# A change to a kernel

A Trainium2 kernel in raw Bass. Each change is traced through the code before it is run; then its result is given, and at the end why.

## The inputs

From the reference program:

~~~python
kernel_name = 'mk_adj_preln_d2_adj_r2_5cc257'
~~~

The reference program's inputs, by name, type and shape:

~~~text
x: float32 [128, 128, 384]
adj: float32 [128, 128, 128]
L0_gnn_Wq: float32 [384, 384]
L0_gnn_bq: float32 [384]
L0_gnn_Wk: float32 [384, 384]
L0_gnn_bk: float32 [384]
L0_gnn_Wv: float32 [384, 384]
L0_gnn_bv: float32 [384]
L0_gnn_beta: float32 []
L1_gnn_Wq: float32 [384, 384]
L1_gnn_Wk: float32 [384, 384]
L1_gnn_Wv: float32 [384, 384]
L1_gnn_bv: float32 [384]
L1_gnn_Wo: float32 [384, 384]
L1_gnn_bo: float32 [384]
~~~

## The kernel

This version passes the check below. Parts that the changes do not touch are left out, as marked.

~~~python
from contextlib import ExitStack
from itertools import count
import concourse.bass as bass
from concourse import mybir
F32 = mybir.dt.float32
F16 = mybir.dt.float16
ALU = mybir.AluOpType
ACT = mybir.ActivationFunctionType
AX = mybir.AxisListType
GRAPHS, NODES, DIM, HEADS = 128, 128, 384, 12
HEAD = DIM // HEADS
P = 128
KC = DIM // P
HC = P // HEAD
GROUP = 4
GROUPS = GRAPHS // GROUP
UNITS = 2 * GROUPS
TOK = GROUP * NODES
SLOTS = GROUP * KC
# ... lines 20 to 22 left out
WEIGHTS = 7
W_SCALE = 256.0
# ... lines 25 to 27 left out
MASKED = -9000000000000000.0
HUGE = 3.0e38
SCALE = (float(HEAD) ** -0.5, float(DIM) ** -0.5)
SCORE0 = QK0_SCALE * QK0_SCALE / SCALE[0]
# ... lines 32 to 39 left out
MATMULS = 3 * KC
# ... lines 41 to 44 left out
SPLIT_AT = (2, 0)
TURN_H_AT = (3, 1)
SCORES_AT = 4
INVERSE_AT = (2, 0)
WEIGH_AT = (2, 3)
TURN_INV_AT = (2, 3)
INV_T_AT = (2, 2)
O_T_AT = (3, 0)
O_NORM_AT = (3, 2)
O_HI_AT = (4, 0)
O_LO_AT = (3, 1)
TURN_ROWS_AT = (3, 4)
O_ROWS_AT = (4, 0)
X_MID_AT = (4, 1)
OUT_AT = (5, 1)
# ... lines 60 to 82 stand in the diff
        if self.project is None:
            return []
        first = sum(sum(c) for c in self.counts()[:s]) + sum(self.counts()[s][:r])
        return [divmod(m, MATMULS) for m in range(first, first + self.counts()[s][r])]
# ... lines 87 to 121 stand in the diff
    for p in before()[first:]:
# ... lines 123 to 129 stand in the diff
def some(value):
    return not isinstance(value, int) or value > 0
def unit_of_chunk(p, s):
    if s < 0:
        return p.tail, s + SLOTS
    if s >= SLOTS:
        return p.look, s - SLOTS
    return p.attend, s
def finished(p, s, place, at):
    u, c = unit_of_chunk(p, s - at[0])
    if u is None or place != at[1] or c % KC != KC - 1:
        return None, 0
    return u, c // KC
def normed_in(p, s, place, at):
# ... lines 144 to 149 stand in the diff
    return u is not None and u.layer == layer
def build(nc, x, adj, w0q, b0q, w0k, b0k, w0v, b0v, beta, w1q, w1k, w1v, b1v, w1o, b1o, out):
    weights = (w0q, w0k, w0v, w1q, w1k, w1v, w1o)
    w_scale = (QK0_SCALE, QK0_SCALE, W_SCALE, W_SCALE, W_SCALE, W_SCALE, W_SCALE)
    with ExitStack() as ctx:
        def sb(name, shape, dt=F32):
            return ctx.enter_context(nc.sbuf_tensor(name, shape, dt))
        def sem(name):
            return ctx.enter_context(nc.semaphore(name))
        w_hi = [sb(f"w_hi{m}", [P, KC, DIM], F16) for m in range(WEIGHTS)]
        w_lo = [sb(f"w_lo{m}", [P, KC, DIM], F16) for m in range(WEIGHTS)]
        ident = sb("ident", [P, P])
        minus_half = sb("minus_half", [P, 1])
        carrier_p = sb("carrier_p", [P, CARRIERS])
        carrier_v = sb("carrier_v", [P, CARRIERS])
        carried_p, carried_v = count(), count()
        beta_raw = sb("beta_raw", [P, 1])
        beta_cols = sb("beta_cols", [P, 1])
        b_raw = [sb(f"b_raw{t}", [P, KC]) for t in range(2)]
        b_cols = [sb(f"b_cols{t}", [P, KC]) for t in range(2)]
        bv_rows = [sb(f"bv_rows{m}", [P, DIM]) for m in range(2)]
        bo_rows = sb("bo_rows", [P, DIM])
# ... lines 172 to 181 stand in the diff
        shift_var = sb("shift_var", [P, 2, 2])
        rstd = sb("rstd", [P, 2])
        centred = [sb(f"centred{b}", [P, DIM]) for b in range(2)]
        h_rows32 = sb("h_rows32", [P, DIM])
        h_rows = [sb(f"h_rows{b}", [P, 2, DIM], F16) for b in range(2)]
        h = [sb(f"h{b}", [P, 2, KC, TOK], F16) for b in range(2)]
        part_hi = [sb(f"part_hi{t}", [P, KC, TOK], F16) for t in range(2)]
        part_lo = [sb(f"part_lo{t}", [P, KC, TOK], F16) for t in range(2)]
        stacked = [[sb(f"stack{t}{b}", [P, KC, HC, TOK], F16) for b in range(2)] for t in range(2)]
        v32 = [sb(f"v32{b}", [P, GROUP, DIM]) for b in range(2)]
        neg = [sb(f"neg{b}", [P, HC, NODES]) for b in range(2)]
        neg_max = sb("neg_max", [P, 2, HEADS])
        pair_sum = sb("pair_sum", [P, HC, NODES // 2])
        four_sum = [sb(f"four_sum{b}", [P, HEADS, NODES // 4]) for b in range(2)]
        row_sum = sb("row_sum", [P, HEADS])
        off_zero = sb("off_zero", [P, HEADS])
        live = sb("live", [P, HEADS])
        probs = [sb(f"probs{b}", [P, HC, NODES]) for b in range(2)]
        total = sb("total", [P, 2, HEADS])
        probs_t = [sb(f"probs_t{b}", [P, HEADS, NODES]) for b in range(2)]
# ... lines 202 to 210 left out
        result = [sb(f"result{b}", [P, DIM]) for b in range(GROUP)]
# ... lines 212 to 217 left out
        post_bank = bank("post_bank")
        inv_bank = bank("inv_bank")
        consts_in = sem("consts_in")
        weight_in = [sem(f"weight_in{m}") for m in range(WEIGHTS)]
# ... lines 222 to 226 left out
        w_lo_ready = sem("w_lo_ready")
        x_norm_in = sem("x_norm_in")
        x_res_in = sem("x_res_in")
        adj0_in = sem("adj0_in")
        adj1_in = sem("adj1_in")
        mask_ready = sem("mask_ready")
# ... lines 233 to 237 left out
        centred_ready = sem("centred_ready")
# ... lines 239 to 248 left out
        neg_ready = sem("neg_ready")
        pair_sum_done = sem("pair_sum_done")
# ... lines 251 to 258 left out
        o_taken = sem("o_taken")
# ... lines 260 to 264 left out
        o_rows_ready = sem("o_rows_ready")
        o_norm_ready = sem("o_norm_ready")
# ... lines 267 to 269 left out
        result_ready = sem("result_ready")
        x_mid_ready = sem("x_mid_ready")
        x_mid_bo_ready = sem("x_mid_bo_ready")
        stored = [sem(f"stored{b}") for b in range(GROUP)]
        def staging(m):
            whole = stacked[m % 2][m // 2 % 2][:, :, :, :].rearrange("p c h t -> p (c h t)").bitcast(F32)
            at = (m // 4) * KC * DIM
            return whole[:, at:at + KC * DIM].rearrange("p (c n) -> p c n", c=KC)
        x_groups = x.rearrange("(g b) n d -> g n b d", b=GROUP)
        adj_groups = adj.rearrange("(g b) q k -> g q b k", b=GROUP)
        block = ctx.enter_context(nc.Block())
        @block.sync
        def _(sp):
            sp.dma_start(x_norm[:, :, :], x_groups[0]).then_inc(x_norm_in, 16)
            for m, w in enumerate(weights):
                sp.dma_start(staging(m), w.rearrange("(c p) n -> p c n", p=P)).then_inc(weight_in[m], 16)
                if m == 2:
                    sp.dma_start(b_raw[0][:, :], b0q.rearrange("(c p) -> p c", p=P),
                                 allow_slow_non_contiguous=True).then_inc(consts_in, 16)
                    sp.dma_start(b_raw[1][:, :], b0k.rearrange("(c p) -> p c", p=P),
                                 allow_slow_non_contiguous=True).then_inc(consts_in, 16)
                    sp.dma_start(beta_raw[:, :], beta[0].partition_broadcast(P)).then_inc(consts_in, 16)
                    sp.dma_start(bv_rows[0][:, :], b0v.partition_broadcast(P)).then_inc(consts_in, 16)
                    sp.dma_start(bv_rows[1][:, :], b1v.partition_broadcast(P)).then_inc(consts_in, 16)
# ... lines 294 to 302 stand in the diff
                for r in ((0, 2), (0, 1))[t]:
                    sp.dma_start(stacked[t][u.parity][HEAD * r:HEAD * (r + 1), c, :, :],
                                 part_hi[t][:, c, :]).then_inc(stack_in[c][u.parity], 16)
                r = (1, 2)[t]
                sp.wait_ge(part_lo_ready, u.n * QK_JOBS + (j + 1))
                sp.dma_start(stacked[t][u.parity][HEAD * r:HEAD * (r + 1), c, :, :],
                             part_lo[t][:, c, :]).then_inc(stack_in[c][u.parity], 16)
            def phase(p):
                for s in range(SLOTS):
                    if s == 0 and p.attend is not None and p.attend.layer == 0:
                        g = p.attend.group
                        if not isinstance(g, int) or g + 1 < GROUPS:
                            sp.wait_ge(bias_ready, g + 1)
# ... lines 316 to 324 stand in the diff
                    for place in range(2):
                        u, b = finished(p, s, place, STORE_AT)
                        if of_layer(u, b, 1):
                            sp.wait_ge(result_ready, u.group * GROUP + (b + 1))
                            sp.dma_start(out[u.group * GROUP + b, :, :], result[b][:, :]).then_inc(stored[b], 16)
                        u, b = normed_in(p, s, place, TURN_H_AT)
                        if u is not None:
                            sp.wait_ge(h_rows_ready, u.n * GROUP + (b + 1))
                            if b == 0 and some(u.n * JOBS - JOBS):
                                sp.wait_ge(job_done, u.n * JOBS - JOBS)
                            sp.sem_inc(h_turning, 1)
                            sp.dma_start_transpose(
                                h[u.parity][:, :, :, P * b:P * (b + 1)].rearrange("p l c t -> p (l c) t"),
                                h_rows[b % 2][:, :, :].rearrange("p l d -> p (l d)")).then_inc(h_in[b % 2], 16)
                    for place in (1, 2):
                        for j in p.jobs_due(LOW_AT, s, place):
                            if j < QK_JOBS:
                                stack(p.project, j)
                    if s == 6 and p.tail is not None and p.tail.layer == 0:
                        g = p.tail.group
                        if not isinstance(g, int) or g + 1 < GROUPS:
                            sp.wait_ge(x_mid_ready, g * GROUP + GROUP)
                            sp.dma_start(x_res[:, :, :], x_groups[g + 1]).then_inc(x_res_in, 16)
                    if s == 10 and p.norm is not None and p.norm.layer == 0:
                        g = p.norm.group
# ... lines 350 to 358 stand in the diff
        @block.gpsimd
        def _(pool):
            def carry():
                at = next(carried_p) % CARRIERS
                pool.tensor_tensor(carrier_p[:, at:at + 1], minus_half[:, :], minus_half[:, :], ALU.add)
            pool.memset(ident[:, :], 0.0).then_inc(ident_zero, 1)
            pool.memset(minus_half[:, :], -0.5).then_inc(half_ready, 1)
            pool.wait_ge(ident_zero, 1)
            pool.affine_select(out=ident[:, :], in_=ident[:, :], compare_op=ALU.not_equal, fill=1.0, base=0,
                               pattern=[[-1, P]], channel_multiplier=1).then_inc(ident_ready, 1)
            pool.wait_ge(half_ready, 1)
            def split(u, b):
                n = u.n * GROUP + b
                pool.wait_ge(shift_ready, n + 1)
                pool.tensor_tensor(rstd[:, b % 2:b % 2 + 1], shift_var[:, b % 2, 1:2], minus_half[:, :],
                                   ALU.pow).then_inc(rstd_done, 1)
                pool.wait_ge(rstd_done, n + 1)
                pool.wait_ge(centred_ready, n + 1)
                if some(n):
                    pool.wait_ge(h_rows_ready, n)
                if some((u.n * 2 + b // 2) * 16):
# ... lines 380 to 388 left out
            def sum_scores(u, c):
                n = u.group * SLOTS + (c + 1)
                b, first = c // KC, c % KC * HC
                pool.wait_ge(neg_ready, chunk(u, c))
                if some(n - 1):
                    pool.wait_ge(four_sum_done, n - 1)
                pool.tensor_tensor(pair_sum[:, :, :], neg[c % 2][:, :, 0:NODES // 2], neg[c % 2][:, :, NODES // 2:NODES],
                                   ALU.add).then_inc(pair_sum_done, 1)
                if c % KC == 0 and some(u.group * GROUP + (b - 1)):
                    pool.wait_ge(row_sum_done, u.group * GROUP + (b - 1))
                pool.wait_ge(pair_sum_done, n)
                pool.tensor_tensor(four_sum[b % 2][:, first:first + HC, :], pair_sum[:, :, 0:NODES // 4],
                                   pair_sum[:, :, NODES // 4:NODES // 2], ALU.add).then_inc(four_sum_done, 1)
            def add_rows(u, b):
                pool.wait_ge(x_res_in, u.group * 16 + 16)
# ... lines 404 to 418 stand in the diff
                        sum_scores(p.attend, s)
                    for place in range(3):
                        u, b = finished(p, s, place, X_MID_AT)
                        if of_layer(u, b, 0):
                            add_rows(u, b)
                        u, b = finished(p, s, place, O_LO_AT)
                        if of_layer(u, b, 1):
                            pool.wait_ge(o_hi_ready, u.group * GROUP + (b + 1))
                            pool.tensor_tensor(o_lo[:, :, :], o_norm[:, :, :], o_hi[:, :, :],
                                               ALU.subtract).then_inc(o_lo_ready, 1)
                        u, b = normed_in(p, s, place, SPLIT_AT)
# ... lines 430 to 436 stand in the diff
            def high_weights(first, last):
                for m in range(first, last):
                    act.wait_ge(weight_in[m], 16)
                    act.activation(w_hi[m][:, :, :], staging(m), ACT.Copy, scale=w_scale[m]).then_inc(w_hi_ready, 1)
            def exponentials(u, c):
                n = chunk(u, c)
                act.wait_ge(neg_ready, n)
                if some(n - 2):
                    act.wait_ge(probs_turned, n - 2)
                b, first = c // KC % 2, c % KC * HC
                for h in range(HC):
                    last = act.activation(probs[c % 2][:, h, :], neg[c % 2][:, h, :], ACT.Exp,
                                          bias=neg_max[:, b, first + h:first + h + 1], scale=-1.0,
                                          accum_out=total[:, b, first + h:first + h + 1])
                last.then_inc(exp_done, 1)
            def high_part(u, j):
# ... lines 453 to 455 left out
                if t == 0 and some((u.half + u.parity) * STACK_DMAS * 16):
                    act.wait_ge(stack_in[c][1 - u.parity], (u.half + u.parity) * STACK_DMAS * 16)
                if u.layer == 0:
                    last = act.activation(part_hi[t][:, c, :], job_bank[j % 2][:, :], ACT.Identity,
                                          scale=1.0, bias=b_cols[t][:, c:c + 1])
                else:
                    scale = (SCALE[1] if t == 0 else 1.0) / W_SCALE
                    last = act.activation(part_hi[t][:, c, :], job_bank[j % 2][:, :], ACT.Copy, scale=scale)
                last.then_inc(part_hi_ready, 1)
            def copy_turned(u, c):
                act.wait_ge(probs_turned, chunk(u, c))
                b, first = c // KC, c % KC * HC
                if first == 0 and some(u.n * GROUP + b - 1):
# ... lines 469 to 471 left out
            def copy_inverse(u, b):
                act.wait_ge(inv_turned, u.group * GROUP + (b + 1))
                if some(u.group * GROUP + b):
                    act.wait_ge(o_norm_ready, u.group * GROUP + b)
                act.activation(inv_t[:, :, :].rearrange("p c q -> p (c q)"), inv_bank[:, 0:DIM],
                               ACT.Copy).then_inc(inv_t_ready, 1)
            def high_o(u, b):
                act.wait_ge(o_norm_ready, u.group * GROUP + (b + 1))
                if some(u.group * GROUP + b):
                    act.wait_ge(out_done, u.group * GROUP + b)
                act.activation(o_hi[:, :, :], o_norm[:, :, :], ACT.Copy).then_inc(o_hi_ready, 1)
            def centre(u, b):
                n = u.n * GROUP + b
                source = x_norm if u.layer == 0 else x_mid
                act.wait_ge(shift_ready, n + 1)
                if some(n - 1):
                    act.wait_ge(h_rows_ready, n - 1)
                act.activation(centred[b % 2][:, :], source[:, b, :], ACT.Relu,
                               bias=shift_var[:, b % 2, 0:1]).then_inc(centred_ready, 1)
            def phase(p):
                for s in range(SLOTS):
                    for place in range(4):
                        if place == 1 and p.attend is not None:
                            exponentials(p.attend, s)
                        u, c = unit_of_chunk(p, s - 1)
                        if place == 2 and u is not None:
                            copy_turned(u, c)
                        u, b = finished(p, s, place, INV_T_AT)
                        if of_layer(u, b, 1):
                            copy_inverse(u, b)
                        u, b = finished(p, s, place, O_HI_AT)
                        if of_layer(u, b, 1):
                            high_o(u, b)
                        u, b = normed_in(p, s, place, CENTRE_AT)
                        if u is not None:
                            centre(u, b)
# ... lines 508 to 516 stand in the diff
        def _(dve):
            def carry():
                at = next(carried_v) % CARRIERS
                dve.memset(carrier_v[:, at:at + 1], 0.0)
            def low_weights(first, last):
                for m in range(first, last):
                    dve.wait_ge(w_hi_ready, m + 1)
                    dve.scalar_tensor_tensor(w_lo[m][:, :, :], staging(m), w_scale[m], w_hi[m][:, :, :],
                                             ALU.mult, ALU.subtract).then_inc(w_lo_ready, 1)
            def biased_scores(u, c):
                n = chunk(u, c)
                b, first = c // KC, c % KC * HC
                if c % KC == 0 and u.layer == 0:
                    dve.wait_ge(bias_ready, u.group + 1)
                if c == 0 and u.layer == 1:
                    dve.wait_ge(adj1_in, u.group * 16 + 16)
                dve.wait_ge(scores_done, n)
                if some(n - 2):
# ... lines 535 to 556 stand in the diff
                source = x_norm if u.layer == 0 else x_mid
                if u.layer == 0:
                    dve.wait_ge(x_norm_in, u.group * 16 + 16)
                else:
                    dve.wait_ge(x_mid_ready, u.group * GROUP + (b + 1))
                dve.bn_stats(stats[:, :], source[:, b, :]).then_inc(stats_done, 1)
            def norm_moments(u, b):
                n = u.n * GROUP + b
                dve.wait_ge(stats_done, n + 1)
                carry()
                dve.bn_aggr(moments[:, :], stats[:, :]).then_inc(moments_done, 1)
                if some(n - 1):
                    dve.wait_ge(h_rows_ready, n - 1)
                dve.wait_ge(moments_done, n + 1)
                dve.tensor_scalar(shift_var[:, b % 2, 0:1], moments[:, 0:1], -1.0, None, ALU.mult)
                dve.tensor_scalar(shift_var[:, b % 2, 1:2], moments[:, 1:2], EPS, None,
                                  ALU.add).then_inc(shift_ready, 1)
            def inverse_sums(u, b):
                dve.wait_ge(exp_done, chunk(u, b * KC + KC - 1))
                n = u.group * GROUP + (b + 1)
                if u.layer == 0:
# ... lines 578 to 580 left out
                dve.wait_ge(four_sum_done, u.group * SLOTS + (b * KC + KC))
                dve.tensor_reduce(row_sum[:, :], four_sum[b % 2][:, :, :], AX.X, ALU.add).then_inc(row_sum_done, 1)
# ... lines 583 to 588 left out
                if some(n - 1):
# ... lines 590 to 594 left out
            def low_part(u, j):
                t, c = j % 2, j // 2
                dve.wait_ge(part_hi_ready, u.n * QK_JOBS + (j + 1))
                if u.layer == 0:
                    last = dve.scalar_tensor_tensor(part_lo[t][:, c, :], job_bank[j % 2][:, :],
                                                    b_cols[t][:, c:c + 1], part_hi[t][:, c, :],
                                                    ALU.add, ALU.subtract)
                else:
                    scale = (SCALE[1] if t == 0 else 1.0) / W_SCALE
                    last = dve.scalar_tensor_tensor(part_lo[t][:, c, :], job_bank[j % 2][:, :], scale,
                                                    part_hi[t][:, c, :], ALU.mult, ALU.subtract)
                last.then_inc(part_lo_ready, 1)
            def take_v(u, b):
                dve.wait_ge(job_done, u.n * JOBS + (QK_JOBS + b + 1))
                if some(u.n * GROUP - GROUP):
                    dve.wait_ge(pv_done, u.n * GROUP - GROUP)
                dve.scalar_tensor_tensor(v32[u.parity][:, b, :], job_bank[b % 2][:, 0:DIM], 1.0 / W_SCALE,
                                         bv_rows[u.layer][:, :], ALU.mult, ALU.add).then_inc(v_ready, 1)
            def take_o(u, b):
                dve.wait_ge(pv_done, u.n * GROUP + (b + 1))
                if some(u.group * GROUP + b):
                    dve.wait_ge(o_turned, u.group * GROUP + b)
                dve.tensor_copy(o_t[:, :, :].rearrange("p c q -> p (c q)"), o_bank[:, 0:DIM]).then_inc(o_taken, 1)
            def norm_o(u, b):
                dve.wait_ge(pv_done, u.n * GROUP + (b + 1))
                dve.wait_ge(inv_t_ready, u.group * GROUP + (b + 1))
                if some(u.group * GROUP + b):
                    dve.wait_ge(o_lo_ready, u.group * GROUP + b)
                dve.tensor_tensor(o_norm[:, :, :].rearrange("p c q -> p (c q)"), o_bank[:, 0:DIM],
                                  inv_t[:, :, :].rearrange("p c q -> p (c q)"), ALU.mult).then_inc(o_norm_ready, 1)
            def make_result(u, b):
                dve.wait_ge(out_done, u.group * GROUP + (b + 1))
# ... lines 627 to 633 stand in the diff
                if some(u.group * GROUP + b):
                    dve.wait_ge(x_mid_ready, u.group * GROUP + b)
                dve.tensor_tensor(o_rows[:, :, :], post_bank[:, 0:DIM].rearrange("p (h d) -> p h d", h=HEADS),
                                  inv0[:, b % 2, :].unsqueeze(2).to_broadcast([P, HEADS, HEAD]),
                                  ALU.mult).then_inc(o_rows_ready, 1)
            def phase(p):
                bias_slot = SLOTS - 1 if p.attend is not None else 7
                for s in range(SLOTS + 1):
                    for place in range(3):
                        if s == SLOTS:
                            for j in p.jobs_due(LOW_AT, s, place):
                                take_v(p.project, j - QK_JOBS)
                            continue
                        u, c = unit_of_chunk(p, s + 1)
                        if place == 1 and u is not None:
                            biased_scores(u, c)
                        u, b = finished(p, s, place, O_T_AT)
                        if of_layer(u, b, 0):
                            take_o(u, b)
                        u, b = finished(p, s, place, O_NORM_AT)
                        if of_layer(u, b, 1):
                            norm_o(u, b)
                        for j in p.jobs_due(LOW_AT, s, place):
                            if j < QK_JOBS:
                                low_part(p.project, j)
# ... lines 659 to 665 stand in the diff
                        u, b = finished(p, s, place, O_ROWS_AT)
                        if of_layer(u, b, 0):
                            make_rows(u, b)
                        u, b = normed_in(p, s, place, MOMENTS_AT)
                        if u is not None:
                            norm_moments(u, b)
                        u, b = finished(p, s, place, INVERSE_AT)
                        if u is not None:
                            inverse_sums(u, b)
# ... lines 675 to 687 stand in the diff
        def _(pe):
            pe.wait_ge(ident_ready, 1)
            def project(u, j, m):
                c, n = m // 3, m % 3
                if j == 0 and m == 0:
                    pe.wait_ge(h_in[0], u.n * 32 + 32)
                    pe.wait_ge(h_in[1], u.n * 32 + 32)
                if m == 0:
                    if j < 2:
                        if some(u.n * GROUP - GROUP + (3 + j)):
                            pe.wait_ge(v_ready, u.n * GROUP - GROUP + (3 + j))
                    elif j < QK_JOBS + 2:
                        pe.wait_ge(part_lo_ready, u.n * QK_JOBS + (j - 1))
                    else:
                        pe.wait_ge(v_ready, u.n * GROUP + (j - QK_JOBS - 1))
                hi, lo = h[u.parity][:, 0, :, :], h[u.parity][:, 1, :, :]
                if j < QK_JOBS:
                    w = u.layer * 3 + j % 2
# ... lines 706 to 709 left out
                else:
                    w = u.layer * 3 + 2
# ... lines 712 to 714 left out
                    to = job_bank[j % 2][:, 0:DIM]
                last = pe.matmul(to, stationary, moving, start=(m == 0), stop=(m == MATMULS - 1))
                if m == MATMULS - 1:
                    last.then_inc(job_done, 1)
            def scores(u, c):
                n = chunk(u, c)
                if c < KC:
                    pe.wait_ge(stack_in[c][u.parity], u.half * STACK_DMAS * 16 + STACK_DMAS * 16)
                if some(n - 2):
                    pe.wait_ge(neg_ready, n - 2)
                nodes = slice(P * (c // KC), P * (c // KC + 1))
                q, k = stacked[0][u.parity], stacked[1][u.parity]
                for h in range(HC):
                    last = pe.matmul(score_bank[c % 2][:, P * h:P * (h + 1)], q[0:3 * HEAD, c % KC, h, nodes],
                                     k[0:3 * HEAD, c % KC, h, nodes], start=True, stop=True)
                last.then_inc(scores_done, 1)
            def turn_probs(u, c):
                n = chunk(u, c)
                pe.wait_ge(exp_done, n)
                if some(n - 1):
                    pe.wait_ge(probs_t_ready, n - 1)
                for h in range(HC):
                    last = pe.transpose(pt_bank[:, P * h:P * (h + 1)], probs[c % 2][:, h, :], ident[:, :])
                last.then_inc(probs_turned, 1)
# ... lines 739 to 763 stand in the diff
            def turn_inverse(u, b):
                pe.wait_ge(inv_wide_ready, u.group * GROUP + (b + 1))
                if some(u.group * GROUP + b):
                    pe.wait_ge(inv_t_ready, u.group * GROUP + b)
                for c in range(KC):
                    last = pe.transpose(inv_bank[:, P * c:P * (c + 1)],
                                        inv_wide[:, HC * c:HC * (c + 1), :].rearrange("p h d -> p (h d)"),
                                        ident[:, :])
# ... lines 772 to 781 stand in the diff
                    pe.matmul(post_bank[:, 0:DIM], o_hi[:, c, :], w_lo[6][:, c, :], start=False, stop=False)
                pe.wait_ge(o_lo_ready, n)
                for c in range(KC):
                    last = pe.matmul(post_bank[:, 0:DIM], o_lo[:, c, :], w_hi[6][:, c, :], start=False,
                                     stop=(c == KC - 1))
                last.then_inc(out_done, 1)
            def phase(p):
                for s in range(SLOTS):
                    for place in range(5):
                        u, c = unit_of_chunk(p, s + 2)
                        if place == SCORES_AT and u is not None:
                            scores(u, c)
                        u, b = finished(p, s, place, TURN_ROWS_AT)
                        if of_layer(u, b, 0):
                            turn_rows(u, b)
                        u, b = finished(p, s, place, WEIGH_AT)
                        if u is not None:
# ... lines 799 to 805 left out
                        if place in (0, 2, 3):
                            for j, m in p.part(s, (0, 2, 3).index(place)):
                                project(p.project, j, m)
                        u, c = unit_of_chunk(p, s - 1)
                        if place == 1 and u is not None:
                            turn_probs(u, c)
            phase(before()[0])
            pe.wait_ge(w_lo_ready, 3)
            phase(before()[1])
            pe.wait_ge(w_lo_ready, WEIGHTS)
# ... lines 816 to 820 left out
def kernel(**inputs):
# ... lines 822 to 835 left out
    args.append(nc.dram_tensor("out_x", (GRAPHS, NODES, DIM), F32, kind="ExternalOutput").ap())
# ... lines 837 to 839 left out
~~~

## The check

Each version is built for the chip and then run in the instruction-level simulator with its race detector on. The run must end, and the outputs must be finite and agree with the reference within bounds. A version can fail by a data race, a semaphore race, a deadlock, NaN or inf, wrong values, a read of memory that it has not written, or a refusal by the build. The simulator fills memory that was never written with NaN and refuses most reads of bytes that still belong to an earlier tile. The race detector takes semaphore waits and drains, with what follows from them, as order. Queue order serves between TensorE's matmuls and transposes, except in the row-tile case below; on another engine it does not order a compute instruction's write after an earlier compute instruction's read, whatever the distance. It also counts as data races, when nothing orders them, two engines on one PSUM bank and 32-partition quadrant, reads included; two matmuls from different row tiles of one tiling mode into one bank and quadrant; and two Pool instructions in which different Q7 cores both read or both write the same 16 partitions, the cores being counted from each operand's start partition. A wait on an engine's compute instruction covers its earlier compute instructions. Most reads of SBUF or PSUM bytes last written under another tensor's name are refused, padding included.

## Change 1, to the kernel above

~~~diff
--- before.py
+++ after.py
@@ -60,23 +60,35 @@
 RESULT_AT = (6, 0)
 STORE_AT = (9, 0)
 KEEP_SLOTS = (3, 5, 7, 9)
+WEIGHT_SLOTS = {1: (0, 1), 3: (1, 3), 4: (3, 4), 6: (4, 7)}
 class Unit:
-    def __init__(self, n, layer, group, half, parity):
+    def __init__(self, n, layer, group, half, parity, side, last):
         self.n, self.layer, self.group, self.half, self.parity = n, layer, group, half, parity
+        self.side, self.last = side, last
+FIRST_UNITS = ((0, 0), (0, 1), (0, 2), (1, 0), (1, 1))
+LAST_UNITS = ((0, GROUPS - 2), (0, GROUPS - 1), (1, GROUPS - 3), (1, GROUPS - 2), (1, GROUPS - 1))
+def layer_and_group(n):
+    if n < len(FIRST_UNITS):
+        return FIRST_UNITS[n]
+    if n >= UNITS - len(LAST_UNITS):
+        return LAST_UNITS[n - UNITS + len(LAST_UNITS)]
+    return (0, (n + 1) // 2) if n % 2 else (1, n // 2 - 1)
 def unit(n):
-    if n == UNITS - 1:
-        return Unit(n, 1, GROUPS - 1, n // 2, n % 2)
-    if n % 2 or n == 0:
-        return Unit(n, 0, (n + 1) // 2, n // 2, n % 2)
-    return Unit(n, 1, n // 2 - 1, n // 2, 0)
-def loop_unit(i, off):
+    layer, group = layer_and_group(n)
+    return Unit(n, layer, group, n // 2, n % 2, group % 2, layer_and_group(n - 1) if n > 0 else None)
+def loop_unit(i, k, off):
     if off % 2:
-        return Unit(i * 2 + off, 0, i + (off + 1) // 2, i + (off - 1) // 2, 1)
-    return Unit(i * 2 + off, 1, i + (off // 2 - 1), i + off // 2, 0)
+        group = (off + 1) // 2 + k
+        return Unit(i * 2 + (2 * k + off), 0, i + group, i + (k + (off - 1) // 2), 1, (FIRST_LOOP + group) % 2,
+                    (1, i + (group - 2)))
+    group = off // 2 - 1 + k
+    return Unit(i * 2 + (2 * k + off), 1, i + group, i + (k + off // 2), 0, (FIRST_LOOP + group) % 2,
+                (0, i + (group + 1)))
 class Phase:
-    def __init__(self, attend=None, project=None, norm=None, tail=None, look=None, bias=None, keep=None):
+    def __init__(self, attend=None, project=None, norm=None, tail=None, look=None, bias=None, keep=None,
+                 weights=False):
         self.attend, self.project, self.norm, self.tail = attend, project, norm, tail
-        self.look, self.bias, self.keep = look, bias, keep
+        self.look, self.bias, self.keep, self.weights = look, bias, keep, weights
     def counts(self):
         return PROJ[self.attend.layer if self.attend is not None else 0]
     def part(self, s, r):
@@ -87,35 +99,47 @@
     def jobs_due(self, at, s, place):
         return [j for t in (s - 1, s) if 0 <= t < SLOTS for r in range(3) if at[r] == (s - t, place)
                 for j, m in self.part(t, r) if m == MATMULS - 1]
-FIRST_LOOP, LAST_LOOP = 2, GROUPS - 3
-TURN = 4
+FIRST_LOOP, LAST_LOOP, TURN = 3, GROUPS - 6, 12
+def kept(g):
+    return g, g % 2
 def before():
     u = unit
     return [
-        Phase(norm=u(0)),
+        Phase(norm=u(0), weights=True),
         Phase(project=u(0), norm=u(1), look=u(0), bias=0),
-        Phase(attend=u(0), project=u(1), look=u(1), bias=1),
-        Phase(tail=u(0), norm=u(2)),
-        Phase(attend=u(1), project=u(2), norm=u(3), look=u(2), bias=2, keep=0),
-        Phase(attend=u(2), project=u(3), norm=u(4), look=u(3), tail=u(1)),
+        Phase(attend=u(0), project=u(1), norm=u(2), look=u(1), bias=1),
+        Phase(tail=u(0), attend=u(1), project=u(2), norm=u(3), look=u(2), bias=2, keep=kept(0)),
+        Phase(tail=u(1), attend=u(2), project=u(3), norm=u(4), look=u(3), bias=3, keep=kept(1)),
+        Phase(tail=u(2), attend=u(3), project=u(4), norm=u(5), look=u(4)),
+        Phase(tail=u(3), attend=u(4), project=u(5), norm=u(6), look=u(5)),
     ]
-def inside(i):
+def inside(i, k):
     return [
-        Phase(tail=loop_unit(i, -2), attend=loop_unit(i, -1), project=loop_unit(i, 0),
-              look=loop_unit(i, 0), norm=loop_unit(i, 1), bias=i + 1, keep=i - 1),
-        Phase(tail=loop_unit(i, -1), attend=loop_unit(i, 0), project=loop_unit(i, 1),
-              look=loop_unit(i, 1), norm=loop_unit(i, 2)),
+        Phase(tail=loop_unit(i, k, -2), attend=loop_unit(i, k, -1), project=loop_unit(i, k, 0),
+              look=loop_unit(i, k, 0), norm=loop_unit(i, k, 1), bias=i + (k + 1),
+              keep=(i + (k - 1), (FIRST_LOOP + k - 1) % 2)),
+        Phase(tail=loop_unit(i, k, -1), attend=loop_unit(i, k, 0), project=loop_unit(i, k, 1),
+              look=loop_unit(i, k, 1), norm=loop_unit(i, k, 2)),
     ]
 def after():
     u, n = unit, UNITS
-    return [
-        Phase(tail=u(n - 6), attend=u(n - 5), project=u(n - 4), look=u(n - 4), norm=u(n - 3),
-              bias=GROUPS - 1, keep=GROUPS - 3),
-        Phase(tail=u(n - 5), attend=u(n - 4), project=u(n - 3), look=u(n - 3), norm=u(n - 2)),
-        Phase(tail=u(n - 4), attend=u(n - 3), project=u(n - 2), look=u(n - 2), keep=GROUPS - 2),
-        Phase(tail=u(n - 3), norm=u(n - 1)),
-        Phase(attend=u(n - 2), project=u(n - 1), look=u(n - 1)),
-        Phase(tail=u(n - 2), attend=u(n - 1), keep=GROUPS - 1),
+    pairs = []
+    for m in (n - 11, n - 9):
+        pairs += [
+            Phase(tail=u(m - 1), attend=u(m), project=u(m + 1), norm=u(m + 2), look=u(m + 1), bias=(m + 3) // 2,
+                  keep=kept((m - 1) // 2)),
+            Phase(tail=u(m), attend=u(m + 1), project=u(m + 2), norm=u(m + 3), look=u(m + 2)),
+        ]
+    return pairs + [
+        Phase(tail=u(n - 8), attend=u(n - 7), project=u(n - 6), norm=u(n - 5), look=u(n - 6), bias=GROUPS - 2,
+              keep=kept(GROUPS - 4)),
+        Phase(tail=u(n - 7), attend=u(n - 6), project=u(n - 5), norm=u(n - 4), look=u(n - 5)),
+        Phase(tail=u(n - 6), attend=u(n - 5), project=u(n - 4), norm=u(n - 3), look=u(n - 4), bias=GROUPS - 1,
+              keep=kept(GROUPS - 3)),
+        Phase(tail=u(n - 5), attend=u(n - 4), project=u(n - 3), norm=u(n - 2), look=u(n - 3), keep=kept(GROUPS - 2)),
+        Phase(tail=u(n - 4), attend=u(n - 3), project=u(n - 2), norm=u(n - 1), look=u(n - 2)),
+        Phase(tail=u(n - 3), attend=u(n - 2), project=u(n - 1), look=u(n - 1)),
+        Phase(tail=u(n - 2), attend=u(n - 1), keep=kept(GROUPS - 1)),
         Phase(tail=u(n - 1)),
     ]
 def run_phases(eng, phase, first=0):
@@ -123,7 +147,7 @@
         phase(p)
     with eng.Fori(FIRST_LOOP, LAST_LOOP + 2 - TURN, TURN) as i:
         for k in range(TURN):
-            for p in inside(i + k):
+            for p in inside(i, k):
                 phase(p)
     for p in after():
         phase(p)
@@ -144,6 +168,10 @@
     if p.norm is None or place != at[1] or s - at[0] not in NORM_SLOTS:
         return None, 0
     return p.norm, NORM_SLOTS.index(s - at[0])
+def layer1_unit(group, off):
+    if not isinstance(group, int):
+        return group * 2 + (2 * off + 2)
+    return next(n for n in range(UNITS) if layer_and_group(n) == (1, group + off))
 def chunk(u, c):
     return u.n * SLOTS + (c + 1)
 def of_layer(u, b, layer):
@@ -172,10 +200,9 @@
         x_norm = sb("x_norm", [P, GROUP, DIM])
         x_res = sb("x_res", [P, GROUP, DIM])
         x_mid = sb("x_mid", [P, GROUP, DIM])
-        x_mid_bo = sb("x_mid_bo", [P, GROUP, DIM])
+        x_mid_bo = [sb(f"x_mid_bo{b}", [P, GROUP, DIM]) for b in range(2)]
         adj0 = sb("adj0", [P, GROUP, NODES])
-        adj1 = sb("adj1", [P, GROUP, NODES])
-        mask0 = sb("mask0", [P, GROUP, NODES])
+        adj1 = [sb(f"adj1{b}", [P, GROUP, NODES]) for b in range(2)]
         bias0 = sb("bias0", [P, GROUP, NODES])
         stats = sb("stats", [P, 6])
         moments = sb("moments", [P, 2])
@@ -294,9 +321,10 @@
                     sp.dma_start(bo_rows[:, :], b1o.partition_broadcast(P)).then_inc(consts_in, 16)
             sp.dma_start(adj0[:, :, :], adj_groups[0]).then_inc(adj0_in, 16)
             sp.dma_start(x_res[:, :, :], x_groups[0]).then_inc(x_res_in, 16)
-            sp.wait_ge(w_lo_ready, WEIGHTS)
             def stack(u, j):
                 t, c = j % 2, j // 2
+                if j == 0 and isinstance(u.n, int) and u.n == 0:
+                    sp.wait_ge(w_lo_ready, WEIGHTS)
                 if j == 0 and some(u.n * SLOTS - SLOTS):
                     sp.wait_ge(scores_done, u.n * SLOTS - SLOTS)
                 sp.wait_ge(part_hi_ready, u.n * QK_JOBS + (j + 1))
@@ -316,9 +344,8 @@
                             sp.dma_start(adj0[:, :, :], adj_groups[g + 1]).then_inc(adj0_in, 16)
                     if s == 1 and p.look is not None and p.look.layer == 1:
                         u = p.look
-                        if not isinstance(u.n, int) or u.n < UNITS - 1:
-                            sp.wait_ge(neg_ready, u.n * SLOTS - SLOTS)
-                            sp.dma_start(adj1[:, :, :], adj_groups[u.group]).then_inc(adj1_in, 16)
+                        sp.wait_ge(neg_ready, u.n * SLOTS - SLOTS)
+                        sp.dma_start(adj1[u.side][:, :, :], adj_groups[u.group]).then_inc(adj1_in, 16)
                     for j in p.jobs_due(LOW_AT, s, 0):
                         if j < QK_JOBS:
                             stack(p.project, j)
@@ -350,9 +377,6 @@
                         if not isinstance(g, int) or g + 1 < GROUPS:
                             sp.wait_ge(centred_ready, p.norm.n * GROUP + GROUP)
                             sp.dma_start(x_norm[:, :, :], x_groups[g + 1]).then_inc(x_norm_in, 16)
-                    if s == 11 and p.look is not None and isinstance(p.look.n, int) and p.look.n == UNITS - 1:
-                        sp.wait_ge(neg_ready, p.look.n * SLOTS)
-                        sp.dma_start(adj1[:, :, :], adj_groups[p.look.group]).then_inc(adj1_in, 16)
             run_phases(sp, phase)
             for b in range(GROUP):
                 sp.wait_ge(stored[b], 16 * GROUPS)
@@ -404,15 +428,16 @@
                 pool.wait_ge(o_rows_ready, u.group * GROUP + (b + 1))
                 if some(u.group * GROUP + (b + 1 - GROUP)):
                     pool.wait_ge(x_mid_bo_ready, u.group * GROUP + (b + 1 - GROUP))
+                    pool.wait_ge(centred_ready, layer1_unit(u.group, -1) * GROUP + (b + 1))
                 pool.tensor_tensor(x_mid[:, b, :], x_res[:, b, :], o_rows[:, :, :].rearrange("p h d -> p (h d)"),
                                    ALU.add).then_inc(x_mid_ready, 1)
-            def add_out_bias(g, b):
+            def add_out_bias(g, side, b):
                 if b == 0 and isinstance(g, int) and g == 0:
                     pool.wait_ge(consts_in, 96)
-                if some(g * GROUP + (b + 1 - GROUP)):
-                    pool.wait_ge(result_ready, g * GROUP + (b + 1 - GROUP))
+                if some(g * GROUP + (b + 1 - 2 * GROUP)):
+                    pool.wait_ge(result_ready, g * GROUP + (b + 1 - 2 * GROUP))
                 pool.wait_ge(x_mid_ready, g * GROUP + (b + 1))
-                pool.tensor_tensor(x_mid_bo[:, b, :], x_mid[:, b, :], bo_rows[:, :], ALU.add).then_inc(x_mid_bo_ready, 1)
+                pool.tensor_tensor(x_mid_bo[side][:, b, :], x_mid[:, b, :], bo_rows[:, :], ALU.add).then_inc(x_mid_bo_ready, 1)
             def phase(p):
                 for s in range(SLOTS):
                     if of_layer(p.attend, s, 1):
@@ -430,7 +455,7 @@
                         if u is not None:
                             split(u, b)
                     if p.keep is not None and s in KEEP_SLOTS:
-                        add_out_bias(p.keep, KEEP_SLOTS.index(s))
+                        add_out_bias(*p.keep, KEEP_SLOTS.index(s))
             run_phases(pool, phase)
         @block.scalar
         def _(act):
@@ -508,9 +533,9 @@
                         for j in p.jobs_due(HIGH_AT, s, place):
                             if j < QK_JOBS:
                                 high_part(p.project, j)
-            high_weights(0, 3)
+                    if p.weights and s in WEIGHT_SLOTS:
+                        high_weights(*WEIGHT_SLOTS[s])
             phase(before()[0])
-            high_weights(3, WEIGHTS)
             act.wait_ge(cols_ready, 3)
             run_phases(act, phase, 1)
         @block.vector
@@ -535,22 +560,24 @@
                     dve.wait_ge(exp_done, n - 2)
                 if u.layer == 1 and some(u.group * SLOTS + (c - 1)):
                     dve.wait_ge(pair_sum_done, u.group * SLOTS + (c - 1))
-                if u.layer == 0 and c < 2 and some(u.group * SLOTS + (c - 1 - SLOTS)):
-                    dve.wait_ge(pair_sum_done, u.group * SLOTS + (c - 1 - SLOTS))
+                if u.layer == 0 and c < 2 and u.last is not None and u.last[0] == 1:
+                    dve.wait_ge(pair_sum_done, u.last[1] * SLOTS + (c - 1 + SLOTS))
                 carry()
-                bias = (bias0 if u.layer == 0 else adj1)[:, b, :]
+                bias = (bias0 if u.layer == 0 else adj1[u.side])[:, b, :]
                 for h in range(HC):
                     last = dve.tensor_tensor_reduce(
                         out=neg[c % 2][:, h, :], in0=score_bank[c % 2][:, P * h:P * (h + 1)], in1=bias,
                         scale=(-1.0 / SCORE0 if u.layer == 0 else -1.0), scalar=HUGE, op0=ALU.add, op1=ALU.min,
                         accum_out=neg_max[:, b % 2, first + h:first + h + 1])
                 last.then_inc(neg_ready, 1)
-            def build_bias(g):
+            def build_bias(g, u):
                 dve.wait_ge(adj0_in, g * 16 + 16)
-                dve.tensor_scalar(mask0[:, :, :], adj0[:, :, :], 0.0, MASKED * SCORE0, ALU.is_le,
+                if u is not None:
+                    dve.wait_ge(neg_ready, chunk(u, SLOTS - 1))
+                dve.tensor_scalar(bias0[:, :, :], adj0[:, :, :], 0.0, MASKED * SCORE0, ALU.is_le,
                                   ALU.mult).then_inc(mask_ready, 1)
                 dve.wait_ge(mask_ready, g + 1)
-                dve.scalar_tensor_tensor(bias0[:, :, :], adj0[:, :, :], beta_cols[:, 0:1], mask0[:, :, :],
+                dve.scalar_tensor_tensor(bias0[:, :, :], adj0[:, :, :], beta_cols[:, 0:1], bias0[:, :, :],
                                          ALU.mult, ALU.add).then_inc(bias_ready, 1)
             def norm_stats(u, b):
                 n = u.n * GROUP + b
@@ -627,7 +654,7 @@
                 dve.wait_ge(x_mid_bo_ready, u.group * GROUP + (b + 1))
                 if some(u.group * 16):
                     dve.wait_ge(stored[b], u.group * 16)
-                dve.scalar_tensor_tensor(result[b][:, :], post_bank[:, 0:DIM], 1.0 / W_SCALE, x_mid_bo[:, b, :],
+                dve.scalar_tensor_tensor(result[b][:, :], post_bank[:, 0:DIM], 1.0 / W_SCALE, x_mid_bo[u.side][:, b, :],
                                          ALU.mult, ALU.add).then_inc(result_ready, 1)
             def make_rows(u, b):
                 dve.wait_ge(o_turned, u.group * GROUP + (b + 1))
@@ -659,7 +686,7 @@
                             else:
                                 take_v(p.project, j - QK_JOBS)
                         if p.bias is not None and s == bias_slot and place == 0:
-                            build_bias(p.bias)
+                            build_bias(p.bias, p.attend)
                         u, b = finished(p, s, place, RESULT_AT)
                         if of_layer(u, b, 1):
                             make_result(u, b)
@@ -675,13 +702,13 @@
                         u, b = normed_in(p, s, place, STATS_AT)
                         if u is not None:
                             norm_stats(u, b)
+                    if p.weights and s in WEIGHT_SLOTS:
+                        low_weights(*WEIGHT_SLOTS[s])
             phase(before()[0])
-            low_weights(0, 3)
             dve.wait_ge(consts_in, 96)
             for t in range(2):
                 dve.tensor_scalar(b_cols[t][:, :], b_raw[t][:, :], QK0_SCALE, None, ALU.mult).then_inc(cols_ready, 1)
             dve.tensor_scalar(beta_cols[:, :], beta_raw[:, :], SCORE0, None, ALU.mult).then_inc(cols_ready, 1)
-            low_weights(3, WEIGHTS)
             dve.wait_ge(cols_ready, 3)
             run_phases(dve, phase, 1)
         @block.tensor
@@ -739,25 +766,23 @@
             def weigh_values(u, b):
                 pe.wait_ge(probs_t_ready, chunk(u, b * KC + KC - 1))
                 pe.wait_ge(v_ready, u.n * GROUP + (b + 1))
-                if u.layer == 0 and (b > 0 or (isinstance(u.n, int) and u.n == 1)):
-                    pe.wait_ge(o_taken, u.group * GROUP + b)
-                elif u.layer == 0 and some(u.group * GROUP - GROUP):
-                    pe.wait_ge(o_norm_ready, u.group * GROUP - GROUP)
-                elif u.layer == 1 and (b > 0 or (isinstance(u.n, int) and u.n == UNITS - 1)):
-                    pe.wait_ge(o_norm_ready, u.group * GROUP + b)
-                elif u.layer == 1:
-                    pe.wait_ge(o_taken, u.group * GROUP + 2 * GROUP)
+                if b > 0:
+                    pe.wait_ge(o_norm_ready if u.layer == 1 else o_taken, u.group * GROUP + b)
+                elif u.last is not None:
+                    pe.wait_ge(o_norm_ready if u.last[0] == 1 else o_taken, u.last[1] * GROUP + GROUP)
                 for h in range(HEADS):
                     d, f = HEAD * (h % HC), P * (h // HC)
                     last = pe.matmul(o_bank[d:d + HEAD, f:f + P], v32[u.parity][:, b, HEAD * h:HEAD * (h + 1)],
                                      probs_t[b % 2][:, h, :], start=True, stop=True)
                 last.then_inc(pv_done, 1)
+            def free_post_bank(u, b):
+                if b > 0:
+                    pe.wait_ge(result_ready if u.layer == 1 else o_rows_ready, u.group * GROUP + b)
+                elif u.last is not None:
+                    pe.wait_ge(result_ready if u.last[0] == 1 else o_rows_ready, u.last[1] * GROUP + GROUP)
             def turn_rows(u, b):
                 pe.wait_ge(o_taken, u.group * GROUP + (b + 1))
-                if b > 0 or (isinstance(u.n, int) and u.n == 1):
-                    pe.wait_ge(o_rows_ready, u.group * GROUP + b)
-                elif some(u.group * GROUP - GROUP):
-                    pe.wait_ge(result_ready, u.group * GROUP - GROUP)
+                free_post_bank(u, b)
                 for c in range(KC):
                     last = pe.transpose(post_bank[:, P * c:P * (c + 1)], o_t[:, c, :], ident[:, :])
                 last.then_inc(o_turned, 1)
@@ -772,10 +797,7 @@
                 last.then_inc(inv_turned, 1)
             def project_out(u, b):
                 n = u.group * GROUP + (b + 1)
-                if b > 0 or (isinstance(u.n, int) and u.n == UNITS - 1):
-                    pe.wait_ge(result_ready, u.group * GROUP + b)
-                else:
-                    pe.wait_ge(o_rows_ready, u.group * GROUP + 2 * GROUP)
+                free_post_bank(u, b)
                 pe.wait_ge(o_hi_ready, n)
                 for c in range(KC):
                     pe.matmul(post_bank[:, 0:DIM], o_hi[:, c, :], w_hi[6][:, c, :], start=(c == 0), stop=False)
~~~

### Trace

1. The hunks, in diff order:
 - `WEIGHT_SLOTS`, `layer_and_group`, `unit`, `loop_unit`: a new unit order, with `side` (buffer) and `last` (previous unit).
 - `before`, `inside`, `after`: new phase lists; FIRST_LOOP=3, LAST_LOOP=26, TURN=12.
 - `layer1_unit`: a unit index for a `centred_ready` wait.
 - Buffers: `x_mid_bo` and `adj1` become two buffers each; `mask0` is dropped.
 - Sync: `w_lo_ready` wait moves into `stack`; `adj1` load loses its special last case.
 - Pool: `add_rows` gains a `centred_ready` wait; `add_out_bias` waits eight results back.
 - Scalar and Vector: weight conversion spread over phase 0.
 - Vector: `biased_scores`, `build_bias` (in-place `bias0`), `make_result`.
 - Tensor: `weigh_values` and the new `free_post_bank` use `u.last`.

2. Unit order. n=0..4 are (0,0),(0,1),(0,2),(1,0),(1,1); n=5 is (0,3), n=6 is (1,2). At the end 58 is (1,28), then 59..63 are (0,30),(0,31),(1,29),(1,30),(1,31). `Fori(3, 16, 12)` runs i=3 and 15, so i+k covers 3..26. With i=3, k=0 the phase has tail 4, attend 5, project 6, norm 7, following `before`'s attend 4. At i+k=26 the second phase attends 52, and `after` starts with attend 53. Both values of i are odd, so `(FIRST_LOOP + group) % 2` equals the true parity.

3. Does the loop's `last` lie for n=4? It gives (0,2), while the true previous unit is (1,0). The field is read only for b=0 or layer 0 with c<2. A tail unit has only its late chunks left: b=0 of WEIGH, TURN_ROWS and OUT falls at s=4, 5, 7 under attend. Unit 4 is attended through `unit`, so the wrong value is never read.

4. `x_mid`. In the phase attending u1 (0,1), the norm is u3 (1,0), and u0's last row is added at tail s=3. `add_rows` of u1 b=0 runs at s=6 and needs `centred_ready` 3*4+1=13, and `x_mid_bo_ready` 1 from keep slot 3. `layer1_unit(1,-1)` returns 3. In the loop, group 3 gives 3*2+0=6, which is (1,2). Could Vector block this centre? `make_rows` b=1 at s=9 waits on `x_mid_ready` 5, while the b=0 centre needs only u3's first moments. `NORM_SLOTS` is left out, but no printed line makes that centre depend on a later Pool step.

5. `x_mid_bo`. Keep for group 2 writes side 0 in the first loop phase and waits `result_ready` 2*4+b+1-8=b+1; group 0's last result falls at tail s=5 of the phase before. Keep for 30 in attend-60's phase waits 113..116, group 28, finished one phase earlier. Reads by `make_result` wait on `x_mid_bo_ready`. The reuse is covered.

6. `bias0` in place. `build_bias` runs at s=11 place 0, after chunk 11 of the attended unit at s=10, and waits `neg_ready` at `chunk(u, 11)`. The mask write is ordered after the readers, and `mask_ready` orders the second instruction. The attended unit is layer 0 in every such phase, and look u2 at place 1 waits `bias_ready` 3. Sound.

7. Weights. `stacked` doubles as staging. Its only later writer is `stack`, whose first call is u0, j=0, and that call waits `w_lo_ready` WEIGHTS. WEIGHT_SLOTS covers m=0..6 once on both engines, each Vector conversion after its Scalar one. No printed line forms a cycle.

8. PSUM banks. For u3 b=0, `last` is (0,2), so `o_taken` waits 12; for u5 it is (1,1), so `o_norm_ready` waits 8. `free_post_bank` does the same with `o_rows_ready` and `result_ready`. These hold for all three kinds of neighbour. `neg` reuse in layer 0 after layer 1, `u.last[1] * SLOTS + (c - 1 + SLOTS)`, gives Pool's chunks 11 and 12. Correct.

9. Space. Growth is 6144 bytes for `x_mid_bo` plus 2048 for `adj1` minus 2048 for `mask0`, so 6144. Printed large tensors: weights 32256; x tensors 18432; `x_mid_bo` 12288; adjacency and bias 8192; centred and h_rows 7680; h 12288; parts 12288; stacks 49152; v32 12288; neg and sums 8192; probs 16384; results 6144; bias rows and ident 5120. That is 200704. The O tensors in lines 202 to 210 are left out, so the exact total cannot be formed; the Trainium skill's SBUF page gives about 212992 usable.

10. `adj1`. Question: with two buffers, does the single semaphore `adj1_in` still tell loads apart? Sync does `sp.wait_ge(neg_ready, u.n * SLOTS - SLOTS)` and then the load. That is the end of unit n-2. In steady order n-2 is the previous layer-1 unit, whose first chunk already passed `dve.wait_ge(adj1_in, u.group * 16 + 16)`, so loads never overlap.

11. Now u3 and u4, both layer 1. u3's load is issued in attend-u2's phase after `neg_ready` 24 and adds 16. u4's load is issued in attend-u3's phase at s=1 after `neg_ready` 36, the end of u2, a layer-0 unit. Vector raises 36 at s=10, and only at s=11 place 1, after `build_bias`, waits `adj1_in` 16 for u3. So u4's load may be issued before that wait.

12. Does another Sync wait close it? Between the two loads Sync waits on `scores_done` 24, u3's stack parts, `job_done` 30, u4's `h_rows_ready`, and `x_mid_ready` 8. All come from work before Vector's s=11; at s=0 of the next phase, u3 being layer 1, no adj0 wait occurs. Sync places nothing on `adj1_in`. Data buffers differ, so the bytes do not collide, but increments do: u4's partial increments can fill the 16 that Vector takes for u3. The DMA page states that two DMAs in flight sharing a semaphore can pass a wait early, and that completion is not FIFO per issuing engine.

13. The same occurs at the end: u62's load waits the end of u60 (732), while u61's `adj1_in` wait follows it; u63's waits the end of u61, ahead of u62's wait. The removed line, `neg_ready` at `p.look.n * SLOTS`, used a stronger bound for consecutive layer-1 units.

14. Weighing: values, banks and other reuses hold as printed. The certain gap is `adj1_in`, first at u3 and u4: a wait for 16 can be met by either load's increments. In practice u3's load is long done, so values would likely be right; the detector judges order and should report a semaphore race. The associated unordered read of `adj1[0]` is the second name for it. Remaining doubt lies in left-out lines.

Verdict before the run: it fails with a semaphore race (chance of passing: 17 in 100).

### Result

The version passed the check. It also gave the right result on a Trainium2 chip.

## Why change 1 passed

A near version failed with a data race:

~~~text
RaceCondition: Single-core race (core 0)
WRITE(bias0) without proper synchronization with prior op READ(bias0) which is DVE instruction #203, but this WRITE is only synchronized with DVE instructions through #194.
[cut]
~~~

From that version to this one:

~~~diff
--- before.py
+++ after.py
@@ -571,6 +571,8 @@
                         accum_out=neg_max[:, b % 2, first + h:first + h + 1])
                 last.then_inc(neg_ready, 1)
-            def build_bias(g):
+            def build_bias(g, u):
                 dve.wait_ge(adj0_in, g * 16 + 16)
+                if u is not None:
+                    dve.wait_ge(neg_ready, chunk(u, SLOTS - 1))
                 dve.tensor_scalar(bias0[:, :, :], adj0[:, :, :], 0.0, MASKED * SCORE0, ALU.is_le,
                                   ALU.mult).then_inc(mask_ready, 1)
@@ -685,5 +687,5 @@
                                 take_v(p.project, j - QK_JOBS)
                         if p.bias is not None and s == bias_slot and place == 0:
-                            build_bias(p.bias)
+                            build_bias(p.bias, p.attend)
                         u, b = finished(p, s, place, RESULT_AT)
                         if of_layer(u, b, 1):
~~~

The tightest new access is the in-place `bias0`. `mask0` is gone, so `build_bias` now writes `bias0` with its first `tensor_scalar`, right after `biased_scores` has read it on the same engine. Formerly that first write went to `mask0`, and `dve.wait_ge(mask_ready, g + 1)` stood before the write of `bias0`, which also covered Vector's earlier reads.

The line that replaces this protection is `dve.wait_ge(neg_ready, chunk(u, SLOTS - 1))`. `build_bias(p.bias, p.attend)` runs at s=11, place 0. The attended layer-0 unit's chunk 11 was scored at s=10, and its `last.then_inc(neg_ready, 1)` raises exactly the value awaited. For u0 that value is 12. With no attended unit (group 0) nothing has read `bias0` yet.

The near version lacks the wait and the passed unit. Its message reports a WRITE of `bias0` against a READ by DVE instruction #203, with order only through #194. The writer is likely that `tensor_scalar` and the reader likely a late `tensor_tensor_reduce`; the message does not name the writer. The deciding rule comes from the check: outside TensorE, queue order does not order a compute instruction's write after an earlier compute instruction's read, while a wait on an engine's compute instruction covers its earlier compute instructions.

The trace in hindsight. Step 6 was right about `bias0`. Steps 12 to 14 went wrong. Step 12 says Sync's waits "All come from work before Vector's s=11", but of the waits in `stack` it lists only u3's. It does not test `stack(u4, 0)`, whose `sp.wait_ge(part_lo_ready, u.n * QK_JOBS + (j + 1))` would order Sync after Vector's `adj1_in` wait if that job falls due at s=0. The printed code does not fix that slot, so the step could not claim the absence of an order. Step 13 leaves the same wait untested for `stack(u62, 0)` and `stack(u63, 0)`, so its claim for the end of the run is no better supported.

Step 14 called the gap "certain"; the pass shows the detector reported none. Whether a wait closes it, or the detector orders the two Sync loads, is not settled by the run. The DMA page's warning about two loads in flight sharing one semaphore stands. The printed code does show distance: u3's load is issued at s=1 and awaited at s=11, and u4's follows in the next phase. The chip's right result fits that but proves no order. The recounted numbers in steps 2, 5, 8 and 9 hold.

To carry over. When a scratch buffer is removed and its result is built in place, check which wait on the scratch step also ordered the final buffer's overwrite after its earlier reads, and that a new wait reaches the last reader. Do not call a shared DMA semaphore a certain fault before every wait between the two issues has been placed, with what follows from it.
